# A change to a kernel

A Trainium2 kernel in raw Bass. Each change is traced through the code before it is run; then its result is given, and at the end why.

## The inputs

The reference program's inputs, by name, type and shape:

~~~text
L0_attn_x: float32 [2, 512, 256]
L0_attn_w_qkv: float32 [768, 256]
L0_attn_w_out: float32 [256, 256]
L0_ffn_Wg: float32 [16, 256]
L0_ffn_W1: float32 [16, 176, 256]
L0_ffn_W3: float32 [16, 176, 256]
L0_ffn_W2: float32 [16, 256, 176]
L0_ffn_Ws1: float32 [352, 256]
L0_ffn_Ws3: float32 [352, 256]
L0_ffn_Ws2: float32 [256, 352]
L0_c: float32 [2, 256]
L0_wmod: float32 [256, 1536]
L1_attn_Wq: float32 [256, 256]
L1_attn_bq: float32 [256]
L1_attn_Wk: float32 [16, 256]
L1_attn_bk: float32 [16]
L1_attn_Wv: float32 [16, 256]
L1_attn_bv: float32 [16]
L1_attn_Wo: float32 [256, 256]
L1_attn_bo: float32 [256]
L1_ffn_w12: float32 [8, 256, 256]
L1_ffn_w3: float32 [8, 256, 128]
L1_ffn_router_w: float32 [8, 256]
L1_ffn_expert_bias: float32 [8]
L1_ffn_sw1: float32 [1024, 256]
L1_ffn_sw2: float32 [1024, 256]
L1_ffn_sw3: float32 [256, 1024]
L1_c: float32 [2, 256]
L1_wmod: float32 [256, 1536]
~~~

## The kernel

This version passes the check below. Parts that the changes do not touch are left out, as marked.

~~~python
from contextlib import ExitStack
import numpy as np
import concourse.bass as bass
from concourse import mybir
F32 = mybir.dt.float32
F32R = mybir.dt.float32r
BF16 = mybir.dt.bfloat16
I32 = mybir.dt.int32
ACT = mybir.ActivationFunctionType
ALU = mybir.AluOpType
X = mybir.AxisListType.X
P = 128
B, S, D = 2, 512, 256
KC = D // P
NT = S // P
H, DH = 16, 16
UNITS = B * H
WIN = 64
KEYS0 = P + WIN
NEG = -2.0 ** 100
# ... lines 21 to 23 left out
OC = H * DH // P
# ... lines 25 to 29 left out
PAIRS = UNITS // 2
THIRDS = 3
# ... lines 32 to 39 left out
AHEAD = 4
GATE_BANK = [(6, 7), (7, 6)]
SLOTS = 4
QUADS = UNITS // SLOTS
BQ = QUADS // B
PER_QUAD = [SLOTS, THIRDS * SLOTS // 2]
# ... lines 46 to 50 left out
START1 = {kb: sum((NT - j) * P for j in ORDER1[:i]) for i, kb in enumerate(ORDER1)}
# ... lines 52 to 55 left out
EXPERTS = [16, 8]
# ... lines 57 to 59 left out
TILES = [SHT[l] + EXPERTS[l] * INTER[l] // P for l in range(2)]
GR = 16
EG = P // GR
HALVES = [n // EG for n in EXPERTS]
TW = 2 * D + D
SELK = 32
TAIL = 2
EARLY = 3
EU = 2 * EARLY
# ... lines 69 to 74 left out
def build(nc, io, out):
    ctx = ExitStack()
    with ctx:
# ... lines 78 to 85 left out
        PS = ctx.enter_context(nc.psum_tensor("PS", [P, 8, 512], F32))
# ... lines 87 to 98 left out
        headmask = sb("headmask", [P, H])
# ... lines 100 to 128 left out
        hF = sb("hF", [P, KC, B, S])
        wmodF = [w[:, :, :].rearrange("p k n -> p (k n)") for w in wmod]
        w_rawF = w_raw[:, :, :].rearrange("p k n -> p (k n)")
        hFF = hF[:, :, :, :].rearrange("p k b t -> p (k b t)")
        gsign = hFF[:, 0:2 * B * D]
        cmpA, cmpB = (w.rearrange("p (t a b) -> p t a b", a=16, b=16)
                      for w in (wmod[0][:, :, :].rearrange("p k n -> p (k n)")[:, 0:B * NT * 16 * 16],
                                hF[:, :, :, :].rearrange("p k b t -> p (k b t)")))
        hR = [sb(f"h_{n}", [P, KC, B, S], F32R) for n in ("hi", "lo")]
        qkR = [sb(f"qk_{n}", [P, 4, S], F32R) for n in ("hi", "lo")]
        q0F = hF[:, :, :, :].rearrange("p k b t -> p (k b) t")
        qF = w_raw[:, :, :].rearrange("p k n -> p (k n)").rearrange("p (m t) -> p m t", t=S)
        q1R = [[wmod0R[:, a, :].rearrange("p (m t) -> p m t", t=S) for a in range(2)],
               [w[:, :, :].rearrange("p k n -> p (k n)").rearrange("p (m t) -> p m t", t=S) for w in wqkv]]
        qk = [sb(f"qk_slot{s}", [P, 2 * S + WIN], F32R) for s in range(SLOTS)]
        k1 = sb("k1", [P, B, S], F32R)
        q_masked = sb("q_masked", [P, SLOTS * S], F32R)
        qm = [q_masked[:, s * S:(s + 1) * S] for s in range(SLOTS)]
# ... lines 147 to 149 left out
        mxT = [sb(f"mxT_{n}", [H * NT, B, P], F32R) for n in ("hi", "lo")]
# ... lines 151 to 157 left out
        probs = [[pair0[u // 2][:, u % 2, :] for u in range(2 * SLOTS)],
                 [pair1[u // 2][:, u % 2, :] for u in range(2 * SLOTS)]]
# ... lines 160 to 163 left out
        oT = [[w[:, :, 0, :] for w in hR], [w[:, :, :] for w in qkR]]
# ... lines 165 to 205 left out
        mod_ps = sem("mod_ps")
# ... lines 207 to 211 left out
        rs_ready = sem("rs_ready")
# ... lines 213 to 215 left out
        hi_ready = sem("hi_ready")
        hl_ready = sem("hl_ready")
        proj = sem("proj")
        qhi = sem("qhi")
        qlo = sem("qlo")
        v_taken = sem("v_taken")
        v1_taken = sem("v1_taken")
        q0F_ready = sem("q0F_ready")
        qF_ready = sem("qF_ready")
# ... lines 225 to 238 left out
        cB_ready = sem("cB_ready")
# ... lines 240 to 253 left out
        ORDER1Q = (2, 0, 1)
# ... lines 255 to 261 left out
        def tail():
            first = TILES[1] - TAIL
            return [(2 * first + k, k // TAIL, first + k % TAIL) for k in range(2 * TAIL)]
# ... lines 265 to 269 left out
        SPLIT0 = {2 * APART0 - 4: APART0, 2 * APART0 - 3: APART0 + 1, 2 * APART0 - 1: APART0 + 2,
                  **{2 * APART0 + k: APART0 + 2 + k for k in range(1, 5)},
                  **{2 * i - 4: i for i in range(EARLY + 2, APART0)}}
        def slot_free0(i):
            before = i - 4
            return before + EARLY + 1 if before < EARLY else 2 * before + 2
# ... lines 276 to 284 stand in the diff
        def store_maxima(eng, l, b):
            for part, done in ((0, "mhi"), (1, "mlo")):
                eng.wait_ge(at[l][done], b + 1)
                eng.dma_start(q_scr[l][b * H:(b + 1) * H, MAXROW[l] + part, :].rearrange("u (t q) -> u t q", q=P),
                              mxT[part][:, b, :].bitcast(F32)).then_inc(at[l][f"mw{b}"], 16)
        @block.sync
        def _(sp):
# ... lines 292 to 314 left out
            for n, (name, w) in enumerate((("wout0", OC), ("wq1", KC), ("wout1", OC))):
# ... lines 316 to 331 left out
            def load_keys_major(l, u):
                if l == 0:
                    p, h = u // 2, u % 2
                    s = p % SLOTS
                    if p >= SLOTS and h == 0:
                        sp.wait_ge(at[0]["st"], 2 * (p - SLOTS + 1))
# ... lines 338 to 341 left out
                s = p % SLOTS
                if p >= SLOTS and h == 0:
                    sp.wait_ge(at[1]["st"], THIRDS * (p - SLOTS + 1))
                sp.dma_start(qk[s][HALF * h:HALF * h + ROWSP, 0:S].bitcast(F32), q_scr[1][u, :, :])\
                    .then_inc(at[1][f"qk{s}"], 16)
            for b in range(B):
# ... lines 348 to 352 left out
                for i, m in enumerate(ORDER0[b]):
                    u = b * H + 8 * (m % 2)
                    for part, done in ((0, qhi), (1, qlo)):
# ... lines 356 to 362 left out
                    if b and i == 2:
# ... lines 364 to 367 left out
                        for u0 in range(2 * SLOTS):
                            load_keys_major(0, u0)
            def load_attention(l, first, last):
                for u in range(first, last):
                    b = u // H
                    if u % H == 0 or (l == 0 and u == 2 * SLOTS):
# ... lines 374 to 379 left out
                    if u in ((H + 3, H + 7), (H + 11, H + 15))[l]:
                        s = (u - H) // 4 % 2
                        load_ffn(l, 1, s, 2 + s)
            def store_rows1(b):
                for part, done in ((0, qhi), (1, qlo)):
                    sp.wait_ge(done, 4 * B + 3 * b + 3)
                    for c in range(KC):
                        u = b * H + 8 * c
                        for row in ((0, 1), (2,))[part]:
                            sp.dma_start(q_scr[1][u:u + 8, row * DH:(row + 1) * DH, :], q1R[b][part][:, c, :].bitcast(F32))\
                                .then_inc(scr1_written, 16)
                    sp.dma_start(k1_scr[b, part, :, :], q1R[b][part][0:DH, 2, :].bitcast(F32)).then_inc(scr1_written, 16)
# ... lines 392 to 397 left out
            load_attention(0, 2 * SLOTS, UNITS)
# ... lines 399 to 407 left out
            load_attention(1, 0, H)
            store_maxima(sp, 1, 1)
            load_attention(1, H, UNITS)
# ... lines 411 to 419 left out
        def _(pool):
# ... lines 421 to 444 left out
            for name, pair, raw in (("wout0", wout[0], w_flat[:, 0:OC, :]), ("wq1", wq1, w_flat[:, 0:KC, :]),
# ... lines 446 to 448 left out
                nc.gpsimd.tensor_tensor(pair[1][:, :, :], raw, pair[0][:, :, :].bitcast(F32), ALU.subtract)\
# ... lines 450 to 453 left out
            def out_low(l, c):
                pool.wait_ge(at[l]["oh"], c + 1)
                b, k = c // OC, c % OC
                nc.gpsimd.tensor_tensor(oT[b][1][:, k, :], oN, oT[b][0][:, k, :].bitcast(F32), ALU.subtract)\
                    .then_inc(at[l]["ol"], 1)
            def attention0():
                for g in range(QUADS):
                    if g == 1:
                        for i in range(2):
                            weights_low(0, i, i)
                    elif g == 4:
# ... lines 465 to 471 stand in the diff
                        weights_low(1, 1, 1)
                    elif c == 3:
                        weights_low(1, 2, 0)
                    out_low(1, c)
            def weights_low(l, i, s):
                f = ff[l]
# ... lines 478 to 481 left out
                nc.gpsimd.tensor_tensor(w[1], fw[s][:, :], w[0].bitcast(F32), ALU.subtract)\
                    .then_inc(f["split"], 1)
            def early_unit(l, u, b):
                f = ff[l]
                pool.wait_ge(f["hi"], u + 1)
                nc.gpsimd.tensor_tensor(hidR[b][1], hid[b], hidR[b][0].bitcast(F32), ALU.subtract)\
                    .then_inc(f["early_lo"], 1)
            def early_units(l):
                for u in range(EU):
# ... lines 491 to 505 left out
        def _(pe):
# ... lines 507 to 510 left out
            def product(dst, left, right, chunks, **flags):
                n, total = 0, chunks * len(PASSES)
                for c in range(chunks):
# ... lines 514 to 525 left out
            for j in range(4):
                ins = shifts(0, j, 7)
            ins.then_inc(mod_ps, 1)
            def shifts_rest0():
                pe.wait_ge(loaded["wmod0b"], 16)
                pe.wait_ge(v_taken, 2)
                pe.wait_ge(q0F_ready, 4)
# ... lines 533 to 543 stand in the diff
                                        wmod[l][:, k, col:col + D], start=k == 0, stop=k == KC - 1)
            def gate0_step(g, i):
                if i == 0:
                    pe.wait_ge(scb_done, 1)
                    pe.wait_ge(loaded["wmod0b"], 16)
                    if g:
                        pe.wait_ge(v_taken, 2 * B)
# ... lines 551 to 553 left out
                if i == B * KC - 1:
                    ins.then_inc(mod_ps, 1)
            def gates1(g):
# ... lines 557 to 560 left out
                if g:
                    ins.then_inc(mod_ps, 1)
# ... lines 563 to 580 left out
            def project0(b, m):
                if m == 0:
                    pe.wait_ge(hl_ready, 2 * b + 2)
# ... lines 584 to 591 left out
                if m < 4:
                    product(PS[:, bank, :], lambda a, c: wqkv[a][:, c, m * P:(m + 1) * P],
                            lambda a, c: hR[a][:, c, b, :], KC).then_inc(proj, 1)
                    return
                for j in range(2):
                    t = 2 * (m - 4) + j
                    ins = product(PS[:, bank, j * D:(j + 1) * D], lambda a, c: hR[a][:, c, b, t * P:(t + 1) * P],
                                  lambda a, c: wqkv[a][:, c, 2 * D:3 * D], KC)
                ins.then_inc(proj, 1)
            def project1(b, m):
                if m == 0:
                    pe.wait_ge(hl_ready, 2 * (4 + b) + 2)
                    pe.wait_ge(split, 2)
                if m >= 2:
                    pe.wait_ge(loaded["wkv1"], 16)
                    pe.wait_ge(h_ready[b], 2 * 2 + 2)
                if (b, m) == (0, 2):
                    pe.wait_ge(y_gated, 2 * B + 2)
                elif (b, m) == (1, 2):
                    pe.wait_ge(qF_ready, 3)
                elif (b, m) == (1, 3):
                    pe.wait_ge(qF_ready, 4)
                bank = BANKS1[b][m]
                if m < 2:
                    ins = product(PS[:, bank, :], lambda a, c: wq1[a][:, c, m * P:(m + 1) * P],
                                  lambda a, c: hR[a][:, c, b, :], KC)
                elif m == 2:
                    for c in range(KC):
                        ins = nc.tensor.matmul(PS[:, bank, :], wkv1[:, c, 0:P], hF[:, c, b, :],
                                               start=c == 0, stop=c == KC - 1)
                else:
                    for t in range(NT):
                        for c in range(KC):
                            ins = nc.tensor.matmul(PS[:, bank, t * DH:(t + 1) * DH], hF[:, c, b, t * P:(t + 1) * P],
                                                   wkv1[:, c, P:], start=c == 0, stop=c == KC - 1)
                ins.then_inc(proj, 1)
            def filler(count, bank):
                for _ in range(count):
                    nc.tensor.matmul(PS[:, bank, :], zeroB[:, :], maskB[:, 0:S], start=True, stop=True)
# ... lines 631 to 647 left out
            def scores1(b, i, pieces=range(3)):
                a = at[1]
                u, s = b * H + i, i % SLOTS
                if pieces[0] == 0:
                    pe.wait_ge(a["qm"], u + 1)
                def products(qt):
# ... lines 654 to 656 left out
                    nc.tensor.matmul(PS[:, scored1(b, i, piece), col:col + WIDTH1[qt]], qm[s][:, qt * P:(qt + 1) * P],
                                     q1R[b][0][:, 2, 0:WIDTH1[qt]], start=col == 0, stop=True, skip_group_check=col > 0)
# ... lines 659 to 670 left out
            def max_rows(l, b):
                a = at[l]
                pe.wait_ge(a["mxd"], (2, 3)[l] * H * (b + 1))
                nc.tensor.transpose(PS[0:H * NT, MAX1_BANK[b] if l else MAX0_BANK, 0:P], nmx[:, b * H * NT:(b + 1) * H * NT], ident[:, :])\
                    .then_inc(a["mt"], 1)
            GATE_HEADS = ((5, 7, 9, 11), (5, 8, 11, 14))
            def local_maxima(beside):
                pe.wait_ge(consts, CONSTS)
                pe.wait_ge(qlo, 4)
                for b in range(B):
                    if b:
                        shifts_rest0()
                    pe.wait_ge(qhi, (4, 6)[b])
                    for s in range(SLOTS):
# ... lines 685 to 687 left out
                    if b:
                        max_rows(0, 0)
                        pe.wait_ge(qhi, 4 * B)
                    for i in range(SLOTS, H):
                        scores0(BQ * b + i // SLOTS, i % SLOTS, b)
                        if i in GATE_HEADS[b]:
                            gate0_step(b, GATE_HEADS[b].index(i))
                filler(4, 6)
# ... lines 696 to 698 left out
            def keys_major(l, u):
                a = at[l]
                if l == 0:
                    half, s = u % 2, u // 2 % SLOTS
                    if half == 0:
                        pe.wait_ge(a[f"qk{s}"], 32 * (u // (2 * SLOTS) + 1))
                    if u >= 2:
                        pe.wait_ge(a["p"], u - 1)
                    for h in range(2):
                        nc.tensor.matmul(PS[:, 2 * half + h, 0:2 * KEYS0], identB[:, :], mask0T, start=True, stop=True)
                    for i in range(2):
                        k = (2 * half + i) * P
                        for h in range(2):
                            rows = slice(HALF * h, HALF * h + ROWSP)
                            ins = nc.tensor.matmul(PS[:, 2 * half + h, i * KEYS0:(i + 1) * KEYS0], qk[s][rows, k:k + P],
# ... lines 714 to 718 left out
                s, b = p % SLOTS, p // (H // 2)
                if third == 0:
                    pe.wait_ge(a[f"qk{s}"], 32 * (p // SLOTS + 1))
                if u >= 2:
                    pe.wait_ge(a["p"], u - 1)
                if u == 0:
                    pe.wait_ge(k1_loaded, 16 * 4)
                    pe.wait_ge(a["mxd"], 3 * H)
                elif u == THIRDS * PAIRS // 2:
# ... lines 728 to 731 left out
                for i, kb in enumerate(((0,), (1, 3), (2,))[third]):
# ... lines 733 to 748 left out
            def values(l, g, blocks):
# ... lines 750 to 756 left out
                for kb in blocks:
                    for s in range(SLOTS):
                        slot = SLOTS * (g % 2) + s
                        if l == 0:
                            col, n = kb * KEYS0, min(KEYS0, S - kb * P)
                            v, rows = V[:, kb, SLOTS * g + s, :], DH + 1
# ... lines 763 to 771 left out
            def project_out(l, b, chunks, first, tiles=range(NT)):
                for t in tiles:
                    bank = Y1_BANK + t // 2 if b else Y0_BANK[l][t // 2]
                    dst = PS[:, bank, (t % 2) * D:(t % 2 + 1) * D]
                    for c in chunks:
                        for i, (a, w) in enumerate(PASSES):
                            start = first and c == chunks[0] and i == 0
                            ins = nc.tensor.matmul(dst, oT[b][a][:, c, t * P:(t + 1) * P], wout[l][w][:, c, :],
                                                   start=start, stop=c == OC - 1 and i == len(PASSES) - 1,
                                                   skip_group_check=not first)
                    if t % 2 and chunks[-1] == OC - 1:
# ... lines 783 to 797 left out
                        pe.wait_ge(split, 1)
                        pe.wait_ge(at[0]["ol"], OC)
                        project_out(0, 0, range(OC), True)
                    values(0, g - 1, (2, 3))
                norm_transposes(1, (0,))
                values(0, QUADS - 1, range(NT))
# ... lines 804 to 812 stand in the diff
                    if i == 1:
                        pe.wait_ge(ff[0]["silu"], LAST0)
                        pe.wait_ge(ff[0]["gu"], LAST0 - EU)
                    scores1(0, i)
                    between(i)
                max_rows(1, 0)
                pe.wait_ge(qhi, 4 * B + 6)
                pe.wait_ge(v1_taken, 2)
                for i in range(AHEAD):
                    scores1(1, i)
# ... lines 823 to 829 stand in the diff
                    pe.wait_ge(split, 3)
                    pe.wait_ge(at[1]["ol"], OC)
                    project_out(1, 0, range(OC), True)
                elif j == 39:
                    norm_transposes(3, (0,))
            def values_pass1(b, beside):
                first = b * THIRDS * PAIRS // 2
                for j in range(first, first + 6):
# ... lines 838 to 868 left out
            def logits(l, b):
# ... lines 870 to 872 left out
                for t in range(NT):
                    for c in range(KC):
                        ins = nc.tensor.matmul(PS[:, LOGIT_BANK, (b * NT + t) * E:(b * NT + t + 1) * E],
                                               hF[:, c, b, t * P:(t + 1) * P], wg[l][:, c, :],
# ... lines 877 to 885 left out
            def combine_table(l, h):
                for b in range(B):
                    if h == 0:
                        pe.wait_ge(cT_ready, 2 * l + 2)
                    else:
                        pe.wait_ge(cB_ready, b + 1)
# ... lines 892 to 896 left out
            def down(l, u, buf, b, w):
                f = ff[l]
                if isinstance(u, int) and u < EU:
                    ge(f["early_lo"], u + 1)
                else:
                    ge(f["lo"], u + 1 - EU)
# ... lines 903 to 908 left out
            def down_apart(l, u, b, w):
# ... lines 910 to 916 left out
                ge(f["lo"], u + 1 - EU)
# ... lines 918 to 922 left out
            def up(l, u, b, w, tile, halves=(0, 1)):
                f = ff[l]
                ge(f["split"], tile + 1)
                for i in halves:
                    if i == 0:
                        ge(f["silu"], u)
                    elif isinstance(u, int) and u <= EU:
                        ge(f["early_hid"], u)
                    else:
                        ge(f["gu"], u - EU)
                    product(PS[:, 4 + i, :], lambda a, c: w[a][:, i * D + c * P:i * D + (c + 1) * P],
                            lambda a, c: hR[a][:, c, b, :], KC).then_inc(f[("g", "u")[i]], 1)
            def early_ffn(l):
# ... lines 936 to 942 left out
                pe.wait_ge(hl_ready, 4 * n + 2)
# ... lines 944 to 956 left out
                pe.wait_ge(hl_ready, 4 * n + 4)
                early_up(3)
                early_up(4)
                early_down(3)
                early_up(5)
                combine_rows(l)
                early_down(4)
                combine_table(l, 0)
# ... lines 965 to 976 stand in the diff
                elif u == TURN + 4:
                    project1(0, 2)
                elif u == TURN + 5:
                    project1(0, 3)
                    project1(0, 0)
                elif u == TURN + 6:
                    project1(0, 1)
            def ffn0():
                early_ffn(0)
                combine_table(0, 1)
                for u in range(EU + 1, LAST0):
# ... lines 988 to 993 left out
            def ffn1():
# ... lines 995 to 1004 left out
                up(1, EU + 1, 1, w3, EARLY)
                down(1, EU, 0, 0, w3)
# ... lines 1007 to 1026 left out
        def _(act):
            def ge(s, value):
                if not (isinstance(value, int) and value <= 0):
                    act.wait_ge(s, value)
            act.wait_ge(loaded["ct"], 16)
            nc.scalar.activation(sc[:, :, :, :], ct[:, :, :, :], ACT.Silu).then_inc(sc_done, 1)
            def take_gate(l, g):
                act.wait_ge(mod_ps, ((2, 4), (6, 6))[l][g])
# ... lines 1035 to 1056 stand in the diff
                normalise(n)
                h_high(n, 0)
                modulate(n, 1)
                h_high(n, 1)
            act.wait_ge(loaded["wqkv"], 16)
            nc.scalar.activation(wqkv[0][:, :, :], w_raw[:, :, :], ACT.Copy).then_inc(wqkv_high, 1)
            norm(0)
            def mask_q(l, b, g, s):
# ... lines 1065 to 1068 left out
                rows = (q1R[b] if l else qkR)[0]
                nc.scalar.activation(qm[s][:, :], rows[:, bass.ds(head // 2, 1), :].rearrange("p m t -> p (m t)").bitcast(F32),
                                     ACT.Copy, scale=headmask[:, bass.ds(4 * head + s, 1)]).then_inc(a["qm"], 1)
            def mask_first(l, b):
                act.wait_ge(qhi, 4 * b + 2)
                act.wait_ge(loaded["headmask"], 16)
                for s in range(SLOTS):
                    mask_q(l, b, BQ * b, s)
            def mask_rest(l, b):
                with act.Fori(BQ * b + 1, BQ * (b + 1)) as g:
                    for s in range(SLOTS):
# ... lines 1080 to 1082 left out
            def max_high(l, b):
                a = at[l]
                act.wait_ge(a["mt"], b + 1)
                nc.scalar.activation(mxT[0][:, b, :], PS[0:H * NT, MAX1_BANK[b] if l else MAX0_BANK, 0:P], ACT.Copy)\
                    .then_inc(a["mhi"], 1)
            def take_v(b):
                for i in range(2):
                    act.wait_ge(proj, 6 * b + 4 + i + 1)
                    for j in range(2):
                        ins = nc.scalar.activation(
                            V[:, 2 * i + j, b * H:(b + 1) * H, 0:DH],
                            PS[:, 4 + 2 * b + i, j * D:(j + 1) * D].rearrange("p (h d) -> p h d", d=DH), ACT.Copy)
                    ins.then_inc(v_taken, 1)
            for m in range(4):
                act.wait_ge(proj, m + 1)
                nc.scalar.activation(qkR[0][:, m, :], PS[:, m, :], ACT.Copy, scale=SCALE if m < 2 else 1.0).then_inc(qhi, 1)
# ... lines 1099 to 1106 left out
            act.wait_ge(at[0]["s"], 2 * H)
            def q0_high(ms):
                for m in ms:
                    act.wait_ge(scr0_written[m], 16 * 3)
                    act.wait_ge(q0F_ready, m + 1)
                    nc.scalar.activation(qkR[0][:, m, :], q0F[:, m, :], ACT.Copy).then_inc(qhi, 1)
# ... lines 1113 to 1120 left out
            def exponentials1(j):
                a = at[1]
                third, p = j % THIRDS, j // THIRDS
                if p >= SLOTS and j % PER_QUAD[1] == 0:
# ... lines 1125 to 1127 left out
                nc.scalar.activation(pair1[p % SLOTS][:, :, third * S:third * S + n], PS[:, PAIR_BANK[j % 2]:PAIR_BANK[j % 2] + 2, 0:n],
                                     ACT.Exp).then_inc(a["p"], 1)
            def exponentials0(u):
                a = at[0]
                g, h, slot = u // SLOTS, u % 2, u % (2 * SLOTS)
                if g >= 2 and u % SLOTS == 0:
# ... lines 1134 to 1146 left out
                    if u == n - 1:
                        store_maxima(act, 0, 1)
                    if u in (2 * n - 1, 3 * n - 1, 4 * n + 1):
                        i = (u + 1) // n - 2
                        weights_high(0, i // 2, i % 2)
                silu_table()
            def take_rows(l):
# ... lines 1154 to 1161 stand in the diff
                f = ff[l]
                i = 2 * p + s
                ge(f[f"w{s}"], 16 * (p + 1))
                if isinstance(i, int) and i < 2:
                    if l:
                        act.wait_ge(ff[0]["w2"], 2 * TILES[0])
                        act.wait_ge(scr1_written, 16 * 8 * B)
                elif isinstance(i, int) and i == 3:
                    act.wait_ge(y_ps, 4 * l + 4)
                elif l == 0 and i > 3:
                    if i not in (APART0, APART0 + 5, APART0 + 6):
                        act.wait_ge(f["w2"], slot_free0(i))
                elif isinstance(i, int) and i == 4:
                    act.wait_ge(f["w2"], EARLY + 1)
                elif not isinstance(i, int) or 3 < i <= TILES[1] - TAIL:
# ... lines 1177 to 1196 left out
            def unit_silu(l, u, b):
                if isinstance(u, int) and u < EU + B:
                    ge(ff[l]["early_hid"], u - 1)
                else:
                    ge(ff[l]["gu"], u - 1 - EU)
                silu(l, u, b)
            def unit_high(l, u, b, routed):
                if routed:
                    ge(ff[l]["hid"], u + 1 - 2 * SHT[l])
                else:
                    ge(ff[l]["gu"], u + 1 - EU)
                high(l, u, b)
            def early_ffn(l):
# ... lines 1210 to 1220 left out
                normalise(n)
                early_high(1)
                early_silu(2)
                modulate(n, 1)
                h_high(n, 1)
                early_high(2)
                weights_high(l, 1, 1)
                router(l)
                for u in (3, 4):
                    early_silu(u)
                    early_high(u)
                weights_high(l, 2, 0)
# ... lines 1233 to 1247 stand in the diff
                    normalise(2, 0)
                elif u == TURN + 3:
                    modulate(2, 0)
                    h_high(2, 0)
                elif u == TURN + 4:
                    act.wait_ge(loaded["bq"], 16)
                    act.wait_ge(loaded["bk"], 16)
                    nc.scalar.activation(bqs[:, :], bq[:, :], ACT.Copy, scale=SCALE).then_inc(act_order, 1)
                    act.wait_ge(act_order, 1)
                    take_q1(0, 2)
                elif u == TURN + 5:
                    take_q1(0, 0)
            def ffn0():
# ... lines 1261 to 1266 stand in the diff
                    unit_high(0, u, u % 2, True)
                    beside_ffn0(u)
            def ffn1():
                def unit(u, b, routed):
                    unit_silu(1, u, b)
                    unit_high(1, u, b, routed)
# ... lines 1273 to 1281 left out
                for b in range(B):
                    unit(EU + b, b, routed(1, 1))
# ... lines 1284 to 1288 left out
                for u, b, i in units[:-1]:
                    unit(u, u % 2, True)
                u = units[-1][0]
                unit_silu(1, u, u % 2)
                unit_high(1, u, u % 2, True)
            def take_q1(b, m):
# ... lines 1295 to 1301 stand in the diff
                act.wait_ge(qF_ready, 3 * b + i + 1)
                nc.scalar.activation(q1R[b][0][:, m, :], qF[:, m, :], ACT.Copy).then_inc(qhi, 1)
# ... lines 1304 to 1320 stand in the diff
                for i in range(AHEAD, 2 * AHEAD):
                    mask_head(1, i)
# ... lines 1323 to 1337 stand in the diff
                    exponentials1(j)
                    beside_first_values(j)
                for j in range(THIRDS * PAIRS // 2, THIRDS * PAIRS):
                    exponentials1(j)
                    beside_last_values(j)
                silu_table()
            act.wait_ge(loaded["headmask"], 16)
            attention0()
            modulate(1, 0)
            h_high(1, 0)
# ... lines 1348 to 1351 left out
        def _(dve):
# ... lines 1353 to 1375 left out
            def norm_scales(n, bs):
                dve.wait_ge(mv_done, B + 2 * B * (n - 1) + 2 * bs.stop if n else B)
                v, r, w = ve[:, bs, :], rs[:, bs, :], nt_[:, bs, :]
                then(ts(v, mv[:, bs, :, 1], EPS, None, ALU.add))
                then(ts(r.bitcast(I32), v.bitcast(I32), 1, None, ALU.logical_shift_right))
                then(ts(r.bitcast(I32), r.bitcast(I32), -1.0, RSQRT_MAGIC, ALU.mult, ALU.add))
                for _ in range(3):
# ... lines 1383 to 1389 stand in the diff
                    ins = ts(xnb[0][:, t, :], x[:, b, t, :], mv[:, b, t, 0:1], rs[:, b, t:t + 1], ALU.subtract, ALU.mult)
                ins.then_inc(xn_ready[b], 1)
            def h_low(n, b):
                for c in range(KC):
                    dve.wait_ge(hi_ready, 2 * (2 * n + b) + c + 1)
                    tt(hR[1][:, c, b, :], hF[:, c, b, :], hR[0][:, c, b, :].bitcast(F32), ALU.subtract)\
                        .then_inc(hl_ready, 1)
            def norm(n):
                l, j = n // 2, 4 * (n % 2)
                norm_scales(n, slice(0, B))
                normalise(n)
                if n == 0:
                    dve.wait_ge(wqkv_high, 1)
                    tt(wqkv[1][:, :, :], w_raw[:, :, :], wqkv[0][:, :, :].bitcast(F32), ALU.subtract).then_inc(wqkv_ready, 1)
                    first_modulation()
                dve.wait_ge(xt_ready, 2 * n + 1)
                for c in range(KC):
                    ts(hF[:, c, 0, :], PS[:, XT_BANK[n][0][c], :], modT[:, l, j + 2 + c, 0:1], modT[:, l, j + c, 0:1],
                       ALU.mult, ALU.add).then_inc(h_ready[0], 1)
                for b in range(B):
                    h_low(n, b)
            flatT = modT[:, :, :, :].rearrange("p l j b -> p (l j b)")
            def first_modulation():
                dve.wait_ge(mod_ps, 1)
# ... lines 1414 to 1417 left out
            def modulation_rest0():
                dve.wait_ge(mod_ps, 3)
# ... lines 1420 to 1429 left out
            def gate_step(l, i):
                g = gate[:, l, :, :, :].rearrange("p g b d -> p (g b d)")
                dve.wait_ge(gate_taken, 2 * (l + 1))
                if i == 0:
                    then(ts(gsign, g, 0.0, 0.5, ALU.is_ge, ALU.subtract))
                elif i == 1:
                    then(stt(g, g, -1.0, g, ALU.mult, ALU.max))
                else:
                    then(stt(g, g, 0.5, gsign, ALU.max, ALU.mult))
# ... lines 1439 to 1452 left out
            def maxima1(b, i):
                a = at[1]
                u = b * H + i
                for piece, qt, k, w in ((0, 0, 2, 2 * P), (1, 2, 1, 3 * P), (2, 3, 1, 4 * P)):
                    dve.wait_ge(a["s"], 3 * u + piece + 1)
                    nc.vector.tensor_reduce(nmx[:, NT * u + qt:NT * u + qt + k],
                                            PS[:, scored1(b, i, piece), 0:k * w].rearrange("p (t k) -> p t k", k=w),
                                            X, ALU.max, negate=True).then_inc(a["mxd"], 1)
            def max_low(l, b):
                a = at[l]
                dve.wait_ge(a["mhi"], b + 1)
                tt(mxT[1][:, b, :], PS[0:H * NT, MAX1_BANK[b] if l else MAX0_BANK, 0:P], mxT[0][:, b, :].bitcast(F32), ALU.subtract)\
                    .then_inc(a["mlo"], 1)
            def outputs(l, g):
                a = at[l]
                blocks = oF.rearrange("p (j c) -> p j c", c=VW)
                ge(a["on"], g)
                dve.wait_ge(a["o"], g + 1)
                nc.vector.transpose(oF, PS[:, O_BANK[l][g % 2], :]).then_inc(a["oe"], 1)
                dve.wait_ge(a["oe"], g + 1)
                nc.vector.reciprocal(rden[:, :], blocks[:, :, DH]).then_inc(a["rd"], 1)
                dve.wait_ge(a["rd"], g + 1)
                half, c = g % 2, g // 2
                packed = oP.rearrange("p (j c) -> p j c", c=VW)[:, :, half * DH:(half + 1) * DH]
                tt(packed, blocks[:, :, 0:DH], rden[:, :].unsqueeze(2).to_broadcast([P, NT * VW // 8, DH]),
                   ALU.mult).then_inc(a["on"], 1)
                if half == 0:
                    return
                dve.wait_ge(a["on"], g + 1)
                ge(a["ol"], c)
                nc.vector.transpose(oN, oP).then_inc(a["od"], 1)
                dve.wait_ge(a["od"], c + 1)
                if l:
                    nc.vector.memset(oN[:, 0:1], 0.0).then_inc(a["oz"], 1)
                    dve.wait_ge(a["oz"], c + 1)
                nc.vector.tensor_copy(oT[c // OC][0][:, c % OC, :], oN).then_inc(a["oh"], 1)
            def maxima_first0(b):
                for s in range(SLOTS):
                    maxima0(BQ * b, s)
            def maxima_rest0(b):
                with dve.Fori(BQ * b + 1, BQ * (b + 1)) as g:
                    for s in range(SLOTS):
                        maxima0(g, s)
            for m in range(4):
                dve.wait_ge(qhi, m + 1)
                stt(qkR[1][:, m, :], PS[:, m, :], SCALE if m < 2 else 1.0, qkR[0][:, m, :].bitcast(F32),
                    ALU.mult, ALU.subtract).then_inc(qlo, 1)
            maxima_first0(0)
            maxima_rest0(0)
            for i, m in enumerate(ORDER0[1]):
                maxima0(BQ, i)
                dve.wait_ge(qhi, 4 + i + 1)
                tt(qkR[1][:, m, :], q0F[:, m, :], qkR[0][:, m, :].bitcast(F32), ALU.subtract).then_inc(qlo, 1)
# ... lines 1506 to 1509 left out
            for i in range(3):
                gate_step(0, i)
# ... lines 1512 to 1532 left out
            def gated_halves(l):
                dve.wait_ge(y_ps, 4 * l + 3)
                first = gate_and_add(l, 0, 1, 0, Y1_BANK)
                dve.wait_ge(y_ps, 4 * l + 4)
                last = gate_and_add(l, 0, 1, 1, Y1_BANK + 1)
                first()
                last()
                norm_scales(2 * l + 1, slice(1, B))
            def attention_outputs0():
                for g in range(BQ):
                    outputs(0, g)
                dve.wait_ge(y_ps, 1)
                aggregate = gate_and_add(0, 0, 0, 0, Y0_BANK[0][0])
                outputs(0, BQ)
# ... lines 1547 to 1551 left out
                normalise(1)
                outputs(0, BQ + 1)
                outputs(0, BQ + 2)
                h_low(1, 0)
                outputs(0, BQ + 3)
# ... lines 1557 to 1559 left out
                early_product(0, 2)
                h_low(1, 1)
            def q1_low(b, m):
                dve.wait_ge(qhi, 4 * B + 3 * b + ORDER1Q.index(m) + 1)
                tt(q1R[b][1][:, m, :], qF[:, m, :], q1R[b][0][:, m, :].bitcast(F32), ALU.subtract).then_inc(qlo, 1)
            def take_v1(b):
                dve.wait_ge(proj, 6 * B + PROJECTED1.index((b, 3)) + 1)
# ... lines 1567 to 1591 stand in the diff
                for i in range(2):
                    dve.wait_ge(y_ps, 4 + i + 1)
                    aggregate = gate_and_add(1, 0, 0, i, Y0_BANK[1][i])
                    aggregate()
                norm_scales(3, slice(0, 1))
                normalise(3)
                outputs(1, BQ)
                outputs(1, BQ + 1)
                h_low(3, 0)
                outputs(1, BQ + 2)
                outputs(1, BQ + 3)
# ... lines 1603 to 1606 left out
                h_low(3, 1)
# ... lines 1608 to 1626 left out
            def combine_parts(c, E):
# ... lines 1628 to 1631 left out
                tt(rows[:, :, 16:16 + E], c, hi, ALU.subtract).then_inc(cp_ready, 1)
            def router0():
# ... lines 1634 to 1637 left out
                tt(lg[:, :, :], raw, r4[0][:, :].unsqueeze(2).to_broadcast([P, T, E]), ALU.subtract).then_inc(z_ready, 1)
# ... lines 1639 to 1663 left out
                for u in range(4, EU):
                    early_product(0, u)
            def router1():
# ... lines 1667 to 1679 left out
                for u in range(4, EU):
                    early_product(1, u)
            def unit_hid(l, u, buf, b, half):
                f = ff[l]
                if isinstance(u, int) and u < EU + B:
# ... lines 1685 to 1687 left out
                tt(hid[buf] if half is None else gu[buf], gact[buf], PS[:, 5, :], ALU.mult).then_inc(f["gu"], 1)
                if half is not None:
                    ge(f["gu"], u + 1 - EU)
                    tt(hid[buf], gu[buf], cB[b][half], ALU.mult).then_inc(f["hid"], 1)
            def unit_low(l, u, buf):
                ge(ff[l]["hi"], u + 1)
                tt(hidR[buf][1], hid[buf], hidR[buf][0].bitcast(F32), ALU.subtract).then_inc(ff[l]["lo"], 1)
            def half_out(l, b, i):
# ... lines 1696 to 1710 stand in the diff
                    elif u == TURN + 1:
                        first()
                        last()
                        norm_scales(2, slice(0, 1))
                    elif u == TURN + 4:
                        h_low(2, 0)
                    elif u == TURN + 5:
                        dve.wait_ge(loaded["bv"], 16)
                        dve.wait_ge(consts, CONSTS)
                        q1_low(0, 2)
# ... lines 1721 to 1731 stand in the diff
                    unit_hid(1, u, buf, b, half)
                    unit_low(1, u, buf)
                def pair(p, kind):
                    for s in range(2):
                        half = 0 if routed(kind, s) else None
                        for b in range(B):
                            unit(4 * p + 2 * s + b, b, b, half)
                dve.wait_ge(cB_ready, sum(HALVES) * B)
                for b in range(B):
                    unit(EU + b, b, b, None)
# ... lines 1742 to 1770 left out
def shape_tables():
# ... lines 1772 to 1775 left out
    first = np.where(band & (c >= WIN), 0.0, NEG)
    causal = np.where(np.arange(P)[None, :] < q, 0.0, NEG)
    bandT = np.where((c >= q) & (c <= q + WIN), 0.0, NEG)
    mask = np.concatenate([first, later, bandT, causal, np.full((P, P), NEG), causal.T], 1).astype(np.float32)
    headmask = (q // DH == np.arange(H)[None, :] % (P // DH)).astype(np.float32)
# ... lines 1781 to 1788 left out
def by_output_rows(w):
    w = w.T.reshape(OC, 2, SLOTS, DH, D).transpose(0, 2, 1, 3, 4)
    return np.ascontiguousarray(w.reshape(OC, P, D))
def ffn_tiles(l, routed, shared):
    tiles = []
    for r, sh in zip(routed, shared):
        sh = np.pad(sh, ((0, SHT[l] * P - sh.shape[0]), (0, 0)))
        r = r.reshape(HALVES[l], EG, INTER[l] // GR, GR, D).transpose(2, 0, 1, 3, 4).reshape(-1, D)
# ... lines 1797 to 1829 left out
~~~

## The check

Each version is built for the chip and then run in the instruction-level simulator with its race detector on. The run must end, and the outputs must be finite and agree with the reference within bounds. A version can fail by a data race, a semaphore race, a deadlock, NaN or inf, wrong values, a read of memory that it has not written, or a refusal by the build. The simulator fills memory that was never written with NaN and refuses most reads of bytes that still belong to an earlier tile.

## Change 1, to the kernel above

~~~diff
--- before.py
+++ after.py
@@ -276,9 +276,10 @@
         def scored1(b, i, piece):
             return SCORE1[b][(3 * i + piece) % len(SCORE1[b])]
         def pieces_at(j):
-            first = 3 * AHEAD + 2 * (j - 2)
-            return [(n // 3, n % 3) for n in (first, first + 1) if 3 * AHEAD <= n < 3 * H]
-        MASKED_AT = {2 + (3 * (i - 2 * AHEAD) + 2) // 2 + 1: i for i in range(2 * AHEAD, H)}
+            first = 3 * AHEAD + 3 * (j - 1)
+            return [(n // 3, n % 3) for n in range(first, first + 3) if 3 * AHEAD <= n < 3 * H]
+        MASKED_AT = {i - AHEAD - 2: i for i in range(2 * AHEAD, H)}
+        MAX_AT = H - AHEAD + 2
         def routed(p, s):
             return 2 * p + s >= SHT[1]
         block = ctx.enter_context(nc.Block())
@@ -465,7 +466,17 @@
                         weights_low(0, 2, 0)
                     if g % 2:
                         out_low(0, g // 2)
+            def causal_lows():
+                for c in range(KC):
+                    pool.wait_ge(hi_ready, 2 * (2 * 2 + 1) + c + 1)
+                    nc.gpsimd.tensor_tensor(hR[1][:, c, 1, :], hF[:, c, 1, :], hR[0][:, c, 1, :].bitcast(F32),
+                                            ALU.subtract).then_inc(hl_ready, 1)
+                for i, m in enumerate(ORDER1Q):
+                    pool.wait_ge(qhi, 4 * B + 3 + i + 1)
+                    nc.gpsimd.tensor_tensor(q1R[1][1][:, m, :], qF[:, m, :], q1R[1][0][:, m, :].bitcast(F32),
+                                            ALU.subtract).then_inc(qlo, 1)
             def attention1():
+                causal_lows()
                 for c in range(CHUNKS):
                     if c == 2:
                         weights_low(1, 0, 0)
@@ -533,11 +544,12 @@
                 for j in range(4, 8):
                     ins = shifts(0, j, SHIFT_BANK)
                 ins.then_inc(mod_ps, 1)
-            def shifts1():
+            def shifts1(js):
                 pe.wait_ge(loaded["wmod1"], 16)
-                for j in range(8):
+                for j in js:
                     ins = shifts(1, j, 7)
-                ins.then_inc(mod_ps, 1)
+                if js[-1] == 7:
+                    ins.then_inc(mod_ps, 1)
             def gate_product(l, g, b, k):
                 col = (2, 5)[g] * D
                 return nc.tensor.matmul(PS[:, GATE_BANK[l][g], b * D:(b + 1) * D], scb[:, k * B + b, :],
@@ -804,9 +816,19 @@
             def causal_maxima():
                 def between(i):
                     if i == 1:
+                        pe.wait_ge(qF_ready, 3)
+                        filler(14, 7)
+                    elif i == 2:
+                        filler(4, 7)
                         norm_transposes(2, (1,))
-                    elif i in (5, 6, 7, 8):
-                        project1(1, {5: 2, 6: 0, 7: 1, 8: 3}[i])
+                    elif i in (6, 7, 8, 9):
+                        project1(1, {6: 2, 7: 0, 8: 1, 9: 3}[i])
+                    elif i < 6:
+                        filler(2, 7)
+                    elif i > 9:
+                        if i == 10:
+                            pe.wait_ge(v1_taken, 2)
+                        filler(2, 7)
                 pe.wait_ge(qhi, 4 * B + 2)
                 pe.wait_ge(v1_taken, 1)
                 for i in range(H):
@@ -823,7 +845,7 @@
             def beside_first_values(j):
                 for i, piece in pieces_at(j):
                     scores1(1, i, (piece,))
-                if j == 21:
+                if j == MAX_AT:
                     max_rows(1, 1)
             def beside_last_values(j):
                 if j == 30:
@@ -965,12 +987,14 @@
                 up(l, EU, 0, weights(l, EARLY), EARLY)
                 early_down(5)
             def beside_ffn0(u):
-                if u == EU + 1:
+                if EU + 1 <= u <= EU + 4:
                     pe.wait_ge(cB_ready, HALVES[0] * B)
-                    shifts1()
-                elif u == EU + 3:
+                    j = 2 * (u - EU - 1)
+                    shifts1((j, j + 1))
+                elif u == EU + 6:
                     pe.wait_ge(shifts1_taken, 1)
                     gates1(0)
+                elif u == EU + 7:
                     gates1(1)
                 elif u == TURN + 3:
                     norm_transposes(2, (0,))
@@ -1035,22 +1059,22 @@
                 nc.scalar.activation(gate[:, l, g, :, :].rearrange("p b d -> p (b d)"), PS[:, GATE_BANK[l][g], :],
                                      ACT.Copy, scale=2.0).then_inc(gate_taken, 1)
             def normalise(n, b=1):
-                act.wait_ge(rs_ready, n + 1)
+                act.wait_ge(rs_ready, n + 1 + (n == 3 or (n, b) == (2, 1)))
                 to = xnb[1 - b if n == 2 else b]
                 for t in range(NT):
                     ins = nc.scalar.activation(to[:, t, :], x[:, b, t, :], ACT.Identity, bias=nm[:, b, t:t + 1],
                                                scale=rs[:, b, t:t + 1])
                 ins.then_inc(xn_ready[b], 1)
-            def modulate(n, b):
+            def modulate(n, b, chunks=range(KC)):
                 l, j = n // 2, 4 * (n % 2)
                 act.wait_ge(xt_ready, 2 * n + b + 1)
                 act.wait_ge(modT_taken, (1, 2, 4, 4)[n])
-                for c in range(KC):
+                for c in chunks:
                     nc.scalar.activation(hF[:, c, b, :], PS[:, XT_BANK[n][b][c], :], ACT.Identity,
                                          bias=modT[:, l, j + c, b:b + 1], scale=modT[:, l, j + 2 + c, b:b + 1])\
                         .then_inc(h_ready[b], 1)
-            def h_high(n, b):
-                for c in range(KC):
+            def h_high(n, b, chunks=range(KC)):
+                for c in chunks:
                     act.wait_ge(h_ready[b], 2 * n + c + 1)
                     nc.scalar.activation(hR[0][:, c, b, :], hF[:, c, b, :], ACT.Copy).then_inc(hi_ready, 1)
             def norm(n):
@@ -1154,8 +1178,8 @@
                 for b in range(B):
                     act.wait_ge(cT_ps, 2 * l + b + 1)
                     nc.scalar.activation(cT[:, b, :], PS[0:SELK, 6 + b, :], ACT.Copy).then_inc(cT_ready, 1)
-            def take_table(l):
-                for i in range(HALVES[l] * B):
+            def take_table(l, half):
+                for i in range(half * B, (half + 1) * B):
                     act.wait_ge(cB_ps, l * HALVES[0] * B + i + 1)
                     nc.scalar.activation(cB[i % B][i // B], PS[:, 6 + i % B, :], ACT.Copy).then_inc(cB_ready, 1)
             def weights_high(l, p, s):
@@ -1233,15 +1257,15 @@
                 early_silu(5)
                 take_rows(l)
                 early_high(5)
-                take_table(l)
+                take_table(l, 0)
             def take_shifts1():
                 act.wait_ge(mod_ps, 5)
                 nc.scalar.activation(modT[:, 1, :, :].rearrange("p j b -> p (j b)"), PS[:, 7, 8 * B:2 * 8 * B], ACT.Copy)\
                     .then_inc(shifts1_taken, 1)
             def beside_ffn0(u):
-                if u == EU + 1:
+                if u == EU + 4:
                     take_shifts1()
-                elif u == EU + 4:
+                elif u == EU + 7:
                     for g in range(2):
                         take_gate(1, g)
                 elif u == TURN + 2:
@@ -1261,6 +1285,8 @@
                 early_ffn(0)
                 for u in range(EU, LAST0):
                     unit_silu(0, u, u % 2)
+                    if u == EU:
+                        take_table(0, 1)
                     if u in SPLIT0:
                         i = SPLIT0[u]
                         weights_high(0, i // 2, i % 2)
@@ -1295,7 +1321,7 @@
                 i = ORDER1Q.index(m)
                 act.wait_ge(proj, 6 * B + PROJECTED1.index((b, m)) + 1)
                 if b:
-                    act.wait_ge(qlo, 4 * B + i + 1)
+                    act.wait_ge(qlo, 4 * B + 3)
                 bank = BANKS1[b][m]
                 bias, scale = (bqs[:, m:m + 1], SCALE) if m < KC else (bk[:, :], 1.0)
                 nc.scalar.activation(qF[:, m, :], PS[:, bank, :], ACT.Identity, bias=bias, scale=scale).then_inc(qF_ready, 1)
@@ -1304,17 +1330,20 @@
             def mask_head(b, i):
                 mask_q(1, b, b * BQ + i // SLOTS, i % SLOTS)
             def causal_maxima():
-                for i in range(SLOTS):
-                    mask_head(0, i)
+                mask_head(0, 0)
+                mask_head(0, 1)
+                take_q1(0, 1)
+                mask_head(0, 2)
+                mask_head(0, 3)
                 exp_table()
-                take_q1(0, 1)
                 for i in range(4, H):
                     mask_head(0, i)
-                    if i == 5:
+                    if i == 6:
+                        normalise(2, 1)
                         modulate(2, 1)
                         h_high(2, 1)
-                    elif i in (8, 9, 10):
-                        take_q1(1, {8: 2, 9: 0, 10: 1}[i])
+                    elif i in (9, 10, 11):
+                        take_q1(1, {9: 2, 10: 0, 11: 1}[i])
                 for i in range(AHEAD):
                     mask_head(1, i)
                 max_high(1, 0)
@@ -1323,15 +1352,16 @@
             def beside_first_values(j):
                 if j in MASKED_AT:
                     mask_head(1, MASKED_AT[j])
-                elif j == 21:
+                elif j == MAX_AT:
                     max_high(1, 1)
             def beside_last_values(j):
                 if j in (29, 35, 41):
                     i = (j - 29) // 6
                     weights_high(1, i // 2, i % 2)
-                elif j == 40:
-                    modulate(3, 0)
-                    h_high(3, 0)
+                elif j in (40, 42):
+                    modulate(3, 0, (j // 2 - 20,))
+                elif j in (43, 44):
+                    h_high(3, 0, (j - 43,))
             def attention1():
                 causal_maxima()
                 for j in range(THIRDS * PAIRS // 2):
@@ -1383,7 +1413,7 @@
                     then(tt(w, r, r, ALU.mult))
                     then(stt(w, w, -0.5, v, ALU.mult, ALU.mult))
                     then(stt(r, w, 1.5, r, ALU.add, ALU.mult))
-                if bs.stop == B - (n == 2):
+                if n == 2 or bs.stop == B:
                     stt(nm[:, bs, :], mv[:, bs, :, 0], -1.0, r, ALU.mult, ALU.mult).then_inc(rs_ready, 1)
             def normalise(n, b=0):
                 for t in range(NT):
@@ -1567,25 +1597,17 @@
                 tt(V1[:, :, b, 0:DH], PS[:, BANKS1[b][3], 0:NT * DH].rearrange("p (t d) -> p t d", d=DH),
                    bv[:, :].unsqueeze(1).to_broadcast([P, NT, DH]), ALU.add).then_inc(v1_taken, 1)
             def attention_outputs1():
-                for i in range(H):
+                for i in range(1, H):
                     maxima1(0, i)
-                    if i == 2:
-                        h_low(2, 1)
-                    elif i == 8:
-                        q1_low(1, 2)
-                    elif i == 9:
-                        q1_low(1, 0)
-                    elif i == 10:
-                        q1_low(1, 1)
+                    if i == 12:
                         take_v1(1)
                 max_low(1, 0)
                 for i in range(H):
                     maxima1(1, i)
-                    if i == 9:
+                    if i == 13:
                         outputs(1, 0)
-                    elif i == 13:
-                        outputs(1, 1)
                 max_low(1, 1)
+                outputs(1, 1)
                 outputs(1, 2)
                 outputs(1, 3)
                 add_output_bias()
@@ -1696,15 +1718,16 @@
                 dve.wait_ge(ff[l]["w2"], (TURN if b == 0 else LAST0) if l == 0 else 2 * TILES[1] - TAIL * (1 - b))
                 return gate_and_add(l, 1, b, i, 2 * b + i)
             def ffn0():
-                dve.wait_ge(cB_ready, HALVES[0] * B)
                 for u in range(EU, LAST0):
+                    if u in (EU, EU + B):
+                        dve.wait_ge(cB_ready, u + B - EU)
                     b, i = unit0(u)
                     unit_hid(0, u, u % 2, b, (i - SHT[0]) % 2)
                     unit_low(0, u, u % 2)
-                    if u == EU + 2:
+                    if u == EU + 5:
                         modulation1()
-                    elif EU + 5 <= u < EU + 8:
-                        gate_step(1, u - EU - 5)
+                    elif EU + 8 <= u < EU + 11:
+                        gate_step(1, u - EU - 8)
                     elif u == TURN:
                         first = half_out(0, 0, 0)
                         last = half_out(0, 0, 1)
@@ -1721,11 +1744,11 @@
                         take_v1(0)
                 q1_low(0, 0)
                 first = half_out(0, 1, 0)
+                maxima1(0, 0)
                 last = half_out(0, 1, 1)
                 first()
                 last()
                 norm_scales(2, slice(1, B))
-                normalise(2, 1)
                 q1_low(0, 1)
             def ffn1():
                 def unit(u, buf, b, half):
~~~

### Trace

1. Hunks in order:
   - `pieces_at`, `MASKED_AT`, `MAX_AT`: new schedule of batch 1 scores, masks and maxima.
   - Pool `causal_lows`: writes `hR[1]` and `q1R[1][1]`, increments `hl_ready` and `qlo`.
   - PE `shifts1(js)`: bank 7, `mod_ps` only at j 7.
   - PE `between`: fillers into bank 7, `qF_ready` and `v1_taken` waits, projections moved to i 6 to 9.
   - PE `max_rows(1, 1)` at `MAX_AT`; `beside_ffn0` spreads shifts and gates.
   - ACT `normalise` threshold; `modulate`/`h_high` take chunks; `take_table` by halves; `take_shifts1` and `take_gate` later.
   - ACT `take_q1` waits `qlo` 4B+3; `causal_maxima` reordered, with `normalise(2, 1)`; `beside_*` moved.
   - DVE `rs_ready` increments; `attention_outputs1` loses the lows, and `take_v1(1)` moves to i 12; `ffn0` waits, with `maxima1(0, 0)` moved in and `normalise(2, 1)` removed.

2. Schedule constants. AHEAD is 4 and H is 16. `pieces_at(1)` gives n = 12, 13, 14; j 6 gives 27 to 29; j 12 gives 45 to 47; j 13 gives nothing. So heads 4 to 15 are each scored once. `MASKED_AT` maps j 2 to head 8 and j 9 to head 15. `MAX_AT` is 14, after the last score at j 12. The counts agree.

3. Does moving increments to Pool make a semaphore race on `hl_ready`? DVE `h_low(2, 0)` brings it to 10. Pool waits `hi_ready` 11 and 12 and gives 11 and 12. ACT's `h_high(2, 1)` follows mask work that depends on projections of batch 0, and those waited for `hl_ready` 10. `project1(1, 0)` waits for 12, and `h_low(3, 0)` comes much later. On `qlo`, batch 0's three DVE lows give 11, and ACT's `act.wait_ge(qlo, 4 * B + 3)` stands before every batch 1 `qF` write, so Pool's 12 to 14 come after. The operands are SBUF tensors, legal on Pool.

4. `rs_ready`. Norms 0 and 1 give 1 and 2. Norm 2 now increments for both slices: 3 and 4. Norm 3 increments only at `bs.stop == B`: 5. ACT waits 3 for (2, 0), 4 for (2, 1) and 5 for n 3. All match.

5. Tables in `ffn0`. `HALVES[0]` is 2, so `cB_ready` reaches 4. ACT takes two in `take_table(0, 0)` and two more at u = EU. DVE waits for 2 at u = EU and for 4 at EU+2. PE waits for 4 before `shifts1` writes bank 7, which closes the reuse of banks 6 and 7. `mod_ps` rises at j 7 (EU+4), where ACT's `take_shifts1` now stands; gates follow at EU+6 and EU+7 and are taken at EU+7.

6. `normalise(2, 1)` moved to ACT after `mask_head(0, 6)`. Can it cycle with PE's `norm_transposes(2, (1,))` in `between(2)`? Reuse of mask slot 2 needs head 2's scores, and `scores1(0, i)` precedes `between(i)`, so they are issued already. `rs_ready` 4 comes from DVE after `maxima1(0, 0)`, whose scores need only `qm` 1. `q1_low(0, 1)` needs `qhi` from `take_q1(0, 1)`, issued after two masks. No cycle here.

7. PE projections. At i 6 `project1(1, 2)` needs `qF_ready` 3 and `h_ready[1]` 6, both from ACT work after mask 6 or earlier. At i 7 `hl_ready` 12 comes from Pool. ACT takes at 9, 10, 11, whose masks need heads 5, 6, 7. At i 9 `project1(1, 3)` waits `qF_ready` 4, from `take_q1(1, 2)` after mask 9, which needs only head 5. These advance.

8. The fillers. i = 0 also falls under `elif i < 6`, so `filler(2, 7)` runs before the i 1 wait on `qF_ready` 3. Is bank 7 still being read then by `take_q1(0, 1)`? The waits suggest that it is `BANKS1[0][1]`, but that table is left out. PE would have only `qhi` 4B+2, `v1_taken` 1 and `qm` 1 by then, none of which covers that read. This stays a possible race.

9. At i 10 PE executes:
   `if i == 10:` / `pe.wait_ge(v1_taken, 2)`
   Who brings `v1_taken` to 2? `take_v1(0)` in DVE's `ffn0` gives 1. The second is `take_v1(1)`, now reached by `if i == 12: take_v1(1)` in DVE's loop, after `maxima1(0, 12)`.

10. Can DVE reach it while PE is stopped in `between(10)`? `maxima1(0, 11)` has u = 11 and waits for `a["s"]` at `3 * u + piece + 1`: 34, 35, 36. PE issues `scores1(0, i)` and then `between(i)`, so by the wait it has scored heads 0 to 10, at most 33 pieces. Head 11 is not issued. DVE stops in `maxima1(0, 11)` at 34, before i = 12, so `take_v1(1)` is never issued.

11. Could another path break the ring? Engine queues are in order: the Trainium skill's PSUM page says ScalarE and VectorE queues are strict FIFO, and TensorE only pulls weight loads ahead while matmuls stay in program order. PE's wait is a plain instruction of its own stream and the scores follow it in program order. The printed calls of `take_v1` are only (0) and (1). Before the change `take_v1(1)` stood at DVE's i 10 and PE waited for `v1_taken` 2 only after its loop, so nothing closed a ring. With i 10 on DVE the new wait would still have been met, since head 10 is scored before `between(10)`; with i 12 it is not.

12. Remaining places. `modulate(3, 0, (j // 2 - 20,))` gives chunks 0 and 1 at j 40 and 42, `h_high` chunks 0 and 1 at 43 and 44: complete, and ordered by `h_ready`. `outputs(1, 0)` and `outputs(1, 1)` stay in order.

13. Weighing. The ring PE `v1_taken` 2 → DVE `take_v1(1)` → `maxima1(0, 12)` → PE `scores1(0, 12)` is closed on every schedule. The bank 7 filler at i 0 would come earlier in time, but it needs a bank table that is left out. The forecast is a deadlock: PE halts after head 10 and DVE at head 11, with ACT and Pool stopping behind them.

Verdict before the run: it deadlocks (chance of passing: 3 in 100).

### Result

The version failed with a data race.

~~~text
PsumBankConflict: PSUM bank conflict (core 0): PE WRITE(PS) and the earlier Activation READ(PS) both use PSUM bank 7, partitions 0-31, and nothing orders them: the earlier instruction is Activation instruction #268 and engine PE is only synchronized with Activation instructions through #266.
Prior Instruction I-5274 : ACT Activation wait:S[proj]>=16 out=[dt.float32@w_raw_set+512:[[1536, 128], [1, 512]]] in=[dt.float32@PS_set+3584:[[4096, 128], [1, 512]], dt.float32@bqs_set+1:[[2, 128], [1, 1]], 0.25, 0] func=ActivationFunctionType.Identity  update:S[qF_ready]++1
Current Instruction I-2953 :  PE Matmult out=[dt.float32@PS_set+3584:[[4096, 128], [1, 512]]] in=[dt.bfloat16@maskB_set:[[1344, 128], [1, 512]], dt.bfloat16@zeroB_set:[[128, 128], [1, 128]]] start_tensor_calc=True stop_tensor_calc=True tile_size=(128, 128) tile_position=(0, 0) 
~~~

## Trying a fix

Step 8 found this race: PE's filler Matmult into bank 7 at head 0 meets ACT Activation #268, the `take_q1(0, 1)` read behind `proj` 16; PE is synchronized only through #266. Narrowing the filler branch cures it. The ring of steps 9 to 11 is mended too, by returning `take_v1(1)` to head 10.

~~~diff
--- before.py
+++ after.py
@@ -824,5 +824,5 @@
                     elif i in (6, 7, 8, 9):
                         project1(1, {6: 2, 7: 0, 8: 1, 9: 3}[i])
-                    elif i < 6:
+                    elif 0 < i < 6:
                         filler(2, 7)
                     elif i > 9:
@@ -1600,5 +1600,5 @@
                 for i in range(1, H):
                     maxima1(0, i)
-                    if i == 12:
+                    if i == 10:
                         take_v1(1)
                 max_low(1, 0)
~~~

The first filler into bank 7 now follows the wait for `qF_ready` 3, which ACT's read itself raises. DVE takes V1 after head 10's maxima, which PE scores before it waits for `v1_taken` 2; `project1(1, 3)` precedes both. No count changes. The remaining risk is in left-out bank tables: fillers at heads 3 to 5 could meet transposes in bank 7, and the new place of `outputs(1, 0)` could close another ring. Both look unlikely. Chance of passing: 80 in 100.

The patched version passed the check.

The pass confirms that both edits together satisfy the check; it was not run on a chip. No run tested either hunk alone, so the `take_v1(1)` edit is proven only by recount. The first edit cures the race without adding a wait. It gives up the head 0 filler, and the second gives up the move of `take_v1(1)` to head 12. Other mends were open, such as the `qF_ready` 3 wait before the head 0 filler.

## Why change 1 failed

A TensorE write to a PSUM bank must be ordered after another engine's earlier read of that bank in the same quadrant. Before change 1 the printed `causal_maxima` had no filler to meet such a read.

The Trainium skill's PSUM page says that a TensorE write and a ScalarE read in one bank and quadrant at once raise `PSUM_COLLISION`, and such reads mostly return wrong data. An earlier filler replaces the projected q.

A wait also must not precede work that its increment needs.

The trace in hindsight. Step 8 found the pair and the missing order, then left it a "possible race" because the bank table was left out. It had named the printed evidence without giving it its weight: the change itself puts `pe.wait_ge(qF_ready, 3)` straight before `filler(14, 7)`, and the third `qF_ready` increment is `take_q1(0, 1)`. That points to a wait that keeps bank 7 writes after that read, and a bank 7 write one head earlier has no such wait.

Step 13 then ranked the later fault first. The race is met at i = 0 and the `v1_taken` wait at i = 10. A race needs no certain schedule, just two conflicting accesses that nothing orders.

Steps 9 to 11 hold when recounted, so the deadlock is in the failing version too. No run shows it, since the check stopped at the race. The patched version does not have it: `take_v1(1)` at `if i == 10` needs head 10's scores and `project1(1, 3)`, both issued before the wait.

To carry over. When filler matmuls are added to a bank with a wait in one branch, run every trip of the branch chain, the first included, and check that each trip that writes the bank comes after that wait or is ordered after the read in another way. Rank an unordered access by where it is first met, ahead of a later deadlock.
